# A change to a kernel

A Trainium2 kernel in Tile for eight cores. Each change is traced through the code before it is run; then its result is given, and at the end why.

## The inputs

From the reference program:

~~~python
kernel_name = 'mk_seq_preln_d1_jaxref_r8_8495e8'
~~~

The reference program's inputs, by name, type and shape, before any split over the cores:

~~~text
L0_attn_x: bfloat16 [4, 1024, 256]
L0_attn_z: bfloat16 [4, 256, 256]
L0_attn_W_bc: bfloat16 [128, 256]
L0_attn_W_dt: bfloat16 [256, 64]
L0_attn_b_dt: bfloat16 [256]
L0_attn_A_log: bfloat16 [256, 32]
L0_attn_D_param: bfloat16 [256]
L0_ffn_conv_w: bfloat16 [256, 2]
L0_ffn_Wq: bfloat16 [256, 128]
L0_ffn_Wk: bfloat16 [256, 128]
L0_ffn_Wv: bfloat16 [256, 256]
L0_ffn_Wg: bfloat16 [256, 256]
L0_ffn_router_w: bfloat16 [16, 16, 2]
L0_ffn_Wout: bfloat16 [256, 256]
~~~

## The kernel

This version passes the check below.

~~~python
import math
from contextlib import ExitStack
import concourse.bass as bass
from concourse import mybir
from concourse.libnrt import (
    PhysicalAddress,
    get_dma_mask_from_physical,
    logical_to_physical_core_id,
)
F32 = mybir.dt.float32
BF = mybir.dt.bfloat16
HF = mybir.dt.float16
OP = mybir.AluOpType
ACT = mybir.ActivationFunctionType
AX = mybir.AxisListType
ENG = mybir.EngineType
GROUPS = [list(range(8))]
EPS = 1e-5
NG = 32
KC = 6
def input_shard_spec():
    return {
        "L0_attn_x": (("core_a", "core_b"), None, None),
        "L0_attn_W_dt": ("hbm", None),
        "L0_attn_b_dt": ("hbm",),
        "L0_attn_A_log": ("hbm", None),
        "L0_attn_D_param": ("hbm",),
    }
def kernel(tc, ins, outs):
    nc = tc.nc
    V, S, G, T = nc.vector, nc.scalar, nc.gpsimd, nc.tensor
    out = outs[0]
    x = ins["L0_attn_x"]
    with ExitStack() as st:
        P = st.enter_context(tc.tile_pool(name="cst", bufs=1))
        PS = st.enter_context(tc.tile_pool(name="ps", bufs=1, space=bass.MemoryType.PSUM))
        early = st.enter_context(ExitStack())
        F = early.enter_context(tc.tile_pool(name="front", bufs=1))
        L = early.enter_context(tc.tile_pool(name="loop", bufs=3))
        psf = st.enter_context(ExitStack())
        PF = psf.enter_context(tc.tile_pool(name="psf", bufs=1, space=bass.MemoryType.PSUM))
        st.enter_context(tc.manual_schedule(engines={ENG.PE, ENG.Activation, ENG.DVE, ENG.Pool, ENG.SP}))
        def bank(i, name, dt=F32):
            return (PS if i < 4 else PF).tile([128, 512 if dt == F32 else 1024], dt, name=name, tag=f"b{i}")
        yrecv = P.tile([128, 8, 128], F32, name="yrecv")
        PIECES = ((0, 2), (2, 3), (3, 4))
        evs = [P.tile([128, 8, 256 * (b - a)], BF, name=f"ev{a}") for a, b in PIECES]
        S.preload_act_table_set("natural_log_exp_and_others")
        xb = P.tile([128, 8, 256], BF, name="xb")
        xr = x[0].rearrange("(c p) d -> p c d", p=128)
        wbc = F.tile([128, 256], BF, name="wbc")
        wdt = F.tile([128, 64], BF, name="wdt")
        alog = F.tile([128, 32], BF, name="alog")
        bdr = F.tile([128, 2, 128], BF, name="bdr")
        nc.sync.dma_start(out=wbc[:], in_=ins["L0_attn_W_bc"][:, :])
        nc.scalar.dma_start(out=wdt[:], in_=ins["L0_attn_W_dt"][:, :])
        for j in range(4):
            (nc.sync if j % 2 == 0 else nc.scalar).dma_start(
                out=xb[:, 2 * j : 2 * j + 2], in_=xr[:, 2 * j : 2 * j + 2]
            )
        nc.scalar.dma_start(
            out=bdr[:, 0], in_=ins["L0_attn_b_dt"][:].unsqueeze(0).broadcast_to([128, 128])
        )
        nc.sync.dma_start(
            out=alog[:], in_=ins["L0_attn_A_log"][:, :]
        )
        nc.sync.dma_start(
            out=bdr[:, 1], in_=ins["L0_attn_D_param"][:].unsqueeze(0).broadcast_to([128, 128])
        )
        idb = F.tile([128, 128], BF, name="idb")
        idf = P.tile([128, 128], F32, name="idf")
        zer = F.tile([128, 512], HF, name="zer")
        G.memset(zer[:], 0.0)
        for t in (idb, idf):
            G.memset(t[:], 0.0)
            G.affine_select(
                out=t[:], in_=t[:], compare_op=OP.not_equal, fill=1.0, base=0,
                pattern=[[-1, 128]], channel_multiplier=1,
            )
        eps = P.tile([128, 1], F32, name="eps")
        G.memset(eps[:], EPS)
        off = (V.partition_id() % 2) * 128
        off_g = (G.partition_id() % 2) * 128
        idh = P.tile([128, 128], HF, name="idh")
        V.tensor_copy(out=idh[:], in_=idb[:])
        ktr = [F.tile([128, 1024], HF, name=f"kt{i}") for i in range(4)]
        for t in ktr:
            G.memset(t[:, 0:1], 0.0)
        wsum = F.tile([128, 1], F32, name="wsum")
        V.tensor_reduce(out=wsum[:], in_=wbc[:], axis=AX.X, op=OP.add)
        V.tensor_scalar(out=wsum[:], in0=wsum[:], scalar1=1.0 / 256, scalar2=None, op0=OP.mult)
        wcf = F.tile([128, 256], F32, name="wcf")
        V.tensor_scalar(out=wcf[:], in0=wbc[:], scalar1=wsum[:], scalar2=None, op0=OP.subtract)
        warm = bank(7, "warm")
        def spin(n):
            for _ in range(n):
                T.matmul(warm[:], zer[:, 0:128], zer[:], start=True, stop=True)
        spin(5)
        pw = bank(6, "pw", BF)
        pc = bank(4, "pc")
        pt = bank(5, "pt")
        T.transpose(pw[0:64, 0:128], wdt[:], idb[:])
        spin(1)
        wdtT = F.tile([64, 128], F32, name="wdtT")
        V.tensor_copy(out=wdtT[:], in_=pw[0:64, 0:128])
        for k in range(2):
            T.transpose(pt[:, 128 * k : 128 * k + 128], wcf[:, 128 * k : 128 * k + 128], idf[:])
        for k in range(2):
            T.matmul(
                pc[:, 128 * k : 128 * k + 128], wcf[0:64, 128 * k : 128 * k + 128], wdtT[:],
                start=True, stop=True,
            )
        wall = F.tile([128, 2, 2, 192], HF, name="wall")
        ptv = pt[:, 0:256].rearrange("p (k n) -> p k n", k=2)[:, :, 64:128]
        pcv = pc[:, 0:256].rearrange("p (k n) -> p k n", k=2)
        S.copy(out=wall[:, 0, :, 128:192], in_=ptv)
        S.copy(out=wall[:, 0, :, 0:128], in_=pcv)
        st6 = F.tile([128, 8, 6], F32, name="st6")
        mv = F.tile([128, 8, 2], F32, name="mv")
        v8 = F.tile([128, 8], F32, name="v8")
        lv = F.tile([128, 8], F32, name="lv")
        rstd = P.tile([128, 8], F32, name="rstd")
        r2 = F.tile([128, 8], F32, name="r2")
        std = F.tile([128, 8], F32, name="std")
        nmean = F.tile([128, 8], F32, name="nmean")
        def stats(cs):
            for c in cs:
                V.bn_stats(out=st6[:, c], in_=xb[:, c])
                if c:
                    V.bn_aggr(out=mv[:, c - 1], in_=st6[:, c - 1])
        stats((0, 1, 2, 3, 4))
        V.tensor_tensor(out=wall[:, 1, :, 0:128], in0=pcv, in1=wall[:, 0, :, 0:128], op=OP.subtract)
        V.tensor_tensor(out=wall[:, 1, :, 128:192], in0=ptv, in1=wall[:, 0, :, 128:192], op=OP.subtract)
        stats((5, 6, 7))
        V.bn_aggr(out=mv[:, 7], in_=st6[:, 7])
        V.tensor_scalar(out=v8[:], in0=mv[:, :, 1], scalar1=EPS, scalar2=None, op0=OP.add)
        V.tensor_scalar(out=nmean[:], in0=mv[:, :, 0], scalar1=-1.0, scalar2=None, op0=OP.mult)
        xT = F.tile([128, 2, 1024], BF, name="xT")
        for j in range(4):
            pk = PS.tile([128, 2, 512], BF, name=f"pk{j}", tag=f"b{j}")
            for c in (2 * j, 2 * j + 1):
                for k in range(2):
                    T.transpose(
                        pk[:, k, 128 * (c % 2) : 128 * (c % 2) + 128], xb[:, c, 128 * k : 128 * k + 128], idb[:]
                    )
            S.copy(out=xT[:, :, 256 * j : 256 * j + 256], in_=pk[:, :, 0:256])
            if j == 1:
                aneg = P.tile([128, 32], F32, name="aneg")
                S.activation(aneg[:], alog[:], ACT.Exp)
                S.mul(out=aneg[:], in_=aneg[:], mul=-1.0)
        S.activation(lv[:], v8[:], ACT.Ln)
        S.activation(rstd[:], lv[:], ACT.Exp, scale=-0.5)
        S.activation(r2[:], lv[:], ACT.Exp, scale=-1.0)
        S.preload_act_table(ACT.Softplus)
        pd = [bank((4, 5, 6, 7)[i], f"pd{i}") for i in range(4)]
        def pdv(c):
            return pd[c // 2][:, 128 * (c % 2) : 128 * (c % 2) + 128]
        def by_position(o, c, lo, hi):
            n = 0
            for a in range(2):
                for k in range(2):
                    T.matmul(
                        o, xT[:, k, 128 * c : 128 * c + 128], wall[:, a, k, lo:hi],
                        start=(n == 0), stop=(n == 3), skip_group_check=True,
                    )
                    n += 1
        for c in range(8):
            by_position(pdv(c), c, 0, 128)
        bct = F.tile([128, 8, 64], F32, name="bct")
        pbc = bank(0, "pbc")
        for c in range(8):
            by_position(pbc[:, 64 * c : 64 * c + 64], c, 128, 192)
        dtT = F.tile([128, 1024], F32, name="dtT")
        zd = F.tile([128, 8, 128], F32, name="zd")
        d32 = F.tile([128, 8, 128], F32, name="d32")
        xcr = F.tile([128, 8, 128], F32, name="xcr")
        duh = F.tile([128, 8, 128], HF, name="duh")
        cth = F.tile([128, 8, 32], HF, name="cth")
        ctT = F.tile([32, 1024], HF, name="ctT")
        dBs, dCs = {}, {}
        def diag(ds, g, col, n, name):
            ds[g] = L.tile([128, n, 128], HF, name=name)
            G.affine_select(
                out=ds[g][:], in_=bct[:, 0:n, col : col + 1].broadcast_to([128, n, 128]), compare_op=OP.is_equal,
                fill=0.0, base=0, pattern=[[0, n], [-1, 128]], channel_multiplier=1,
            )
        def diag_b(g):
            diag(dBs, g, g, 8, "dB")
        def diag_c(g):
            diag(dCs, g, 32 + g, KC, "dC")
        def centre(eng, off, c):
            eng.tensor_scalar(
                out=xcr[:, c], in0=xb[:, c, bass.ds(off, 128)], scalar1=nmean[:, c : c + 1],
                scalar2=r2[:, c : c + 1], op0=OP.add, op1=OP.mult,
            )
        ptd = [bank(2 + h, f"ptd{h}") for h in range(2)]
        for h in range(2):
            for c in range(4 * h, 4 * h + 4):
                V.scalar_tensor_tensor(
                    out=zd[:, c], in0=pdv(c), scalar=rstd[:, c : c + 1], in1=bdr[:, 0],
                    op0=OP.mult, op1=OP.add,
                )
            S.activation(d32[:, 4 * h : 4 * h + 4], zd[:, 4 * h : 4 * h + 4], ACT.Softplus)
            if h == 0:
                S.copy(out=bct[:], in_=pbc[:].rearrange("p (c n) -> p c n", c=8))
            for c in range(4):
                T.transpose(ptd[h][:, 128 * c : 128 * c + 128], d32[:, 4 * h + c], idf[:])
        S.preload_act_table(ACT.Exp)
        for c in range(6):
            centre(G, off_g, c)
        diag_b(0)
        diag_b(1)
        for c in range(6, 8):
            centre(V, off, c)
        V.tensor_copy(out=cth[:], in_=bct[:, :, 32:64])
        pct = bank(1, "pct", HF)
        for c in range(8):
            T.transpose(pct[0:32, 128 * c : 128 * c + 128], cth[:, c], idh[:])
        for h in range(2):
            cs = slice(4 * h, 4 * h + 4)
            V.tensor_tensor(out=duh[:, cs], in0=d32[:, cs], in1=xcr[:, cs], op=OP.mult)
        V.tensor_copy(out=ctT[:], in_=pct[0:32, :])
        psf.close()
        psw = st.enter_context(ExitStack())
        PW = psw.enter_context(
            tc.tile_pool(name="psw", bufs=2, space=bass.MemoryType.PSUM, reuse_waits="tile")
        )
        cbs, ats, wps, zs, kTs = {}, {}, {}, {}, {}
        def load_c(g):
            a = 128 * KC if g < NG - 1 else 0
            cbs[g] = L.tile([128, 1024 - a], HF, name="cb" if a else "cl", bufs=4 if a else 1)
            nc.sync.dma_start(
                out=cbs[g][:], in_=ctT[g : g + 1, a:1024].unsqueeze(1).broadcast_to([1, 128, 1024 - a])
            )
        def decay(g):
            ats[g] = L.tile([128, 1024], HF, name="at")
            S.activation(ats[g][:], dtT[:], ACT.Exp, scale=aneg[:, g : g + 1])
        def inject(g):
            wps[g] = PW.tile([128, 1024], F32, name="wp")
            for c in range(8):
                T.matmul(
                    wps[g][:, 128 * c : 128 * c + 128], duh[:, c], dBs[g][:, c], start=True, stop=True,
                    skip_group_check=True,
                )
        def scan(g):
            V.tensor_tensor_scan(
                out=ktr[g % 4][:, 1:1024], data0=wps[g][:, 0:1023], data1=ats[g][:, 1:1024], initial=0.0,
                op0=OP.add, op1=OP.mult,
            )
        def scan_half(g, h):
            k, a, b = ktr[g % 4], 512 * h, 512 * h + 512
            V.tensor_tensor_scan(
                out=k[:, max(a, 1) : b], data0=wps[g][:, max(a, 1) - 1 : b - 1], data1=ats[g][:, max(a, 1) : b],
                initial=k[:, a - 1 : a] if h else 0.0, op0=OP.add, op1=OP.mult,
            )
        def turn(g):
            pk = bank(2 + g % 2, f"kT{g}", HF)
            k = ktr[g % 4]
            for c in range(KC):
                T.transpose(pk[:, 128 * c : 128 * c + 128], k[:, 128 * c : 128 * c + 128], idh[:])
            kTs[g] = L.tile([128, KC, 128], HF, name="kTs")
            S.copy(out=kTs[g][:].rearrange("p c d -> p (c d)"), in_=pk[:, 0 : 128 * KC])
        def sums_turned(g):
            for c in range(KC):
                T.matmul(
                    yp[c // 4][:, 128 * (c % 4) : 128 * (c % 4) + 128], dCs[g][:, c], kTs[g][:, c],
                    start=False, stop=False, skip_group_check=True,
                )
        def read(g):
            a = 128 * KC
            zs[g] = L.tile([128, 1024], HF, name="z")
            (V if g % 2 == 0 else G).tensor_tensor(
                out=zs[g][:, a:1024], in0=ktr[g % 4][:, a:1024], in1=cbs[g][:], op=OP.mult
            )
        def sums(g, cs):
            for c in cs:
                T.matmul(
                    yp[c // 4][:, 128 * (c % 4) : 128 * (c % 4) + 128], zs[g][:, 128 * c : 128 * c + 128], idh[:],
                    start=False, stop=(g == NG - 1), skip_group_check=True,
                )
        load_c(0)
        load_c(1)
        load_c(2)
        inject(0)
        ats[0] = L.tile([128, 1024], HF, name="at")
        for h in range(2):
            S.activation(ats[0][:, 512 * h : 512 * h + 512], ptd[h][:], ACT.Exp, scale=aneg[:, 0:1])
        for h in range(2):
            S.copy(out=dtT[:, 512 * h : 512 * h + 512], in_=ptd[h][:])
        scan(0)
        decay(1)
        off_s = (S.partition_id() % 2) * 128
        inject(1)
        yp = [bank(r, f"yp{r}") for r in range(2)]
        for r in range(2):
            T.matmul(yp[r][:], zer[:, 0:128], zer[:], start=True, stop=False, skip_group_check=True)
        xce = F.tile([128, 8, 128], F32, name="xce")
        due = F.tile([128, 8, 128], F32, name="due")
        xst = F.tile([128, 8, 128], F32, name="xst")
        gbc = F.tile([128, 8, 32], F32, name="gbc")
        gt_ = F.tile([128, 8], F32, name="gt_")
        def own(step):
            if step == 0:
                pass
            elif step == 1:
                V.tensor_tensor(out=gbc[:], in0=bct[:, :, 0:32], in1=bct[:, :, 32:64], op=OP.mult)
                V.tensor_reduce(out=gt_[:], in_=gbc[:], axis=AX.X, op=OP.add)
                V.tensor_tensor(out=std[:], in0=v8[:], in1=rstd[:], op=OP.mult)
            elif 2 <= step < 6:
                cs = slice(2 * step - 4, 2 * step - 2)
                G.tensor_tensor(out=due[:, cs], in0=d32[:, cs], in1=xcr[:, cs], op=OP.mult)
            elif 6 <= step < 10:
                for c in (2 * step - 12, 2 * step - 11):
                    S.mul(out=due[:, c], in_=due[:, c], mul=gt_[:, c : c + 1])
                    S.mul(out=xce[:, c], in_=xcr[:, c], mul=v8[:, c : c + 1])
            elif 10 <= step < 14:
                cs = slice(2 * step - 20, 2 * step - 18)
                G.tensor_tensor(
                    out=xce[:, cs], in0=xce[:, cs], in1=bdr[:, 1].unsqueeze(1).broadcast_to([128, 2, 128]),
                    op=OP.mult,
                )
                for c in (2 * step - 20, 2 * step - 19):
                    S.mul(out=xst[:, c], in_=xb[:, c, bass.ds(off_s, 128)], mul=std[:, c : c + 1])
            elif 14 <= step < 22:
                c = step - 14
                sl = slice(128 * (c % 4), 128 * (c % 4) + 128)
                for t in (due, xce, xst):
                    T.matmul(yp[c // 4][:, sl], idf[:], t[:, c], start=False, stop=False, skip_group_check=True)
        wk = P.tile([128, 2, 128], BF, name="wk")
        wv = P.tile([128, 2, 256], BF, name="wv")
        wq = P.tile([128, 2, 128], BF, name="wq")
        wg = P.tile([128, 2, 256], BF, name="wg")
        wo = P.tile([128, 2, 256], BF, name="wo")
        rw = P.tile([128, 256, 2], BF, name="rw")
        cwb = P.tile([128, 2, 2], BF, name="cwb")
        cwf = P.tile([128, 2, 2], F32, name="cwf")
        wgp = P.tile([128, 2, 16, 16], BF, name="wgp")
        wkr = P.tile([128, 4, 2, 128], HF, name="wkr")
        wkl = P.tile([128, 4, 2, 128], HF, name="wkl")
        rc = P.tile([128, 3, 64, 4], F32, name="rc")
        rs = P.tile([128, 3, 64, 4], F32, name="rs")
        xr_ = P.tile([128, 3, 32, 2, 4], F32, name="xr_")
        mask = P.tile([128, 4, 4, 16], F32, name="mask")
        def wload(t, key):
            nc.sync.dma_start(out=t[:], in_=ins[key][:, :].rearrange("(k p) n -> p k n", p=128))
        def load_ffn_a():
            wload(wk, "L0_ffn_Wk")
            wload(wv, "L0_ffn_Wv")
            nc.sync.dma_start(
                out=rw[:].rearrange("p d r -> p (d r)"),
                in_=ins["L0_ffn_router_w"][:, :, :].flatten().unsqueeze(0).broadcast_to([128, 512]),
            )
            nc.sync.dma_start(out=cwb[:], in_=ins["L0_ffn_conv_w"][:, :].rearrange("(k p) r -> p k r", p=128))
        def load_ffn_b():
            wload(wq, "L0_ffn_Wq")
            wload(wg, "L0_ffn_Wg")
            wop = ins["L0_ffn_Wout"][:, :].rearrange("(h e) n -> e h n", e=16)
            for k in range(2):
                nc.sync.dma_start(out=wo[:, k], in_=wop[8 * k : 8 * k + 8])
        def prep_steps():
            S.copy(out=cwf[:], in_=cwb[:])
            yield
            S.copy(out=wkr[:, 0], in_=wk[:])
            yield
            for k in range(2):
                S.copy(out=wgp[:, k], in_=wg[:, k].rearrange("p (h e) -> p e h", e=16))
                yield
            wk3 = wk[:].rearrange("p k (h i) -> p (k h) i", i=4)
            for dl in range(3):
                for i in range(4):
                    ang = (dl + 1) / 10000.0 ** (i / 4.0)
                    S.mul(out=rc[:, dl, :, i], in_=wk3[:, :, i], mul=math.cos(ang))
                    yield
                    S.mul(out=rs[:, dl, :, i], in_=wk3[:, :, i], mul=math.sin(ang))
                    yield
        prep = prep_steps()
        for g in range(NG):
            if 3 <= g + 3 < NG:
                load_c(g + 3)
            if 0 < g < NG - 1:
                scan(g)
            if g:
                turn(g - 1)
            if g + 2 < NG:
                decay(g + 2)
            if g:
                read(g - 1)
            if g + 2 < NG:
                diag_b(g + 2)
            if g < NG - 1:
                diag_c(g)
            if 2 <= g + 1 < NG:
                inject(g + 1)
            own(g)
            if g:
                sums_turned(g - 1)
                sums(g - 1, range(KC, 8))
            if g == 2:
                load_ffn_a()
            if g == 4:
                load_ffn_b()
            if g == 11:
                cc = st.enter_context(
                    tc.collective(replica_groups=GROUPS, shared_outs=[yrecv[:]] + [e[:] for e in evs], sems=4)
                )
            if g >= 12:
                for _ in range(2):
                    next(prep, None)
        last = NG - 1
        z = zs[last] = L.tile([128, 1024], HF, name="z")
        def read_last(eng, a, b):
            eng.tensor_tensor(out=z[:, a:b], in0=ktr[last % 4][:, a:b], in1=cbs[last][:, a:b], op=OP.mult)
        scan_half(last, 0)
        read_last(G, 0, 384)
        read_last(V, 384, 512)
        scan_half(last, 1)
        read_last(V, 512, 1024)
        S.preload_act_table_set("natural_log_exp_and_others")
        ysend = P.tile([128, 8, 128], F32, name="ysend")
        for h in range(2):
            sums(last, range(4 * h, 4 * h + 4))
            for c in range(4 * h, 4 * h + 4):
                o_, i_ = ysend[:, c], yp[h][:, 128 * (c % 4) : 128 * (c % 4) + 128]
                if c in (4, 5, 6):
                    V.tensor_scalar(out=o_, in0=i_, scalar1=rstd[:, c : c + 1], scalar2=None, op0=OP.mult)
                else:
                    S.mul(out=o_, in_=i_, mul=rstd[:, c : c + 1])
        inc = cc.remote_dma_broadcast_einops(
            yrecv[:], ysend[:], remote_sem=cc.sems[0], rearrange="R P S F -> S P R F"
        )
        cc.wait_inc(cc.sems[0], inc, acquire=[yrecv[:]])
        x1 = yrecv[:].rearrange("p (l f) d -> p l (f d)", l=4)
        early.close()
        psw.close()
        PF = st.enter_context(tc.tile_pool(name="psz", bufs=1, space=bass.MemoryType.PSUM, reuse_waits="tile"))
        Q = st.enter_context(tc.tile_pool(name="tail", bufs=1, reuse_waits="tile"))
        kb = [bank(4 + l, f"kb{l}") for l in range(4)]
        def spin2(n, o=None):
            for _ in range(n):
                T.matmul((o or kb[3])[:], idh[:], wv[:].rearrange("p k n -> p (k n)"), start=True, stop=True)
        spin2(24)
        for _ in prep:
            pass
        def rotate(dl):
            c4 = rc[:, dl].rearrange("p (h r) i -> p h r i", r=2)
            s4 = rs[:, dl].rearrange("p (h r) i -> p h r i", r=2)
            G.tensor_tensor(out=xr_[:, dl, :, 0], in0=c4[:, :, 0], in1=s4[:, :, 1], op=OP.add)
            G.tensor_tensor(out=xr_[:, dl, :, 1], in0=c4[:, :, 1], in1=s4[:, :, 0], op=OP.subtract)
            xf = xr_[:, dl].rearrange("p h r i -> p (h r i)")
            hf = wkr[:, dl + 1].rearrange("p k n -> p (k n)")
            S.copy(out=hf, in_=xf)
            G.tensor_tensor(out=wkl[:, dl + 1].rearrange("p k n -> p (k n)"), in0=xf, in1=hf, op=OP.subtract)
        rotate(0)
        rotate(1)
        rd = Q.tile([128, 256], F32, name="rd")
        V.tensor_tensor(out=rd[:], in0=rw[:, :, 0], in1=rw[:, :, 1], op=OP.subtract)
        wvr = Q.tile([128, 2, 256], F32, name="wvr")
        V.tensor_tensor(out=wvr[:], in0=wv[:], in1=rd[:].unsqueeze(1).broadcast_to([128, 2, 256]), op=OP.mult)
        wdf = Q.tile([128, 2, 16], F32, name="wdf")
        wvm = Q.tile([128, 32], F32, name="wvm")
        wv3 = wv[:].rearrange("p k (h e) -> p (k h) e", e=16)
        V.tensor_reduce(out=wvm[:], in_=wv3, axis=AX.X, op=OP.add)
        V.tensor_reduce(
            out=wdf[:].rearrange("p k h -> p (k h)"),
            in_=wvr[:].rearrange("p k (h e) -> p (k h) e", e=16), axis=AX.X, op=OP.add,
        )
        V.tensor_scalar(out=wvm[:], in0=wvm[:], scalar1=1.0 / 16, scalar2=None, op0=OP.mult)
        wd = Q.tile([128, 2, 16], HF, name="wd")
        V.tensor_copy(out=wd[:], in_=wdf[:])
        wvc = Q.tile([128, 2, 16, 16], HF, name="wvc")
        for k in range(2):
            V.tensor_tensor(
                out=wvc[:, k].rearrange("p e h -> p h e"), in0=wv3[:, 16 * k : 16 * k + 16],
                in1=wvm[:, 16 * k : 16 * k + 16].unsqueeze(2).broadcast_to([128, 16, 16]), op=OP.subtract,
            )
        s26 = Q.tile([128, 4, 6], F32, name="s26")
        mv2 = Q.tile([128, 4, 2], F32, name="mv2")
        rs2 = Q.tile([128, 4], F32, name="rs2")
        for l in range(4):
            V.bn_stats(out=s26[:, l], in_=x1[:, l])
            if l:
                V.bn_aggr(out=mv2[:, l - 1], in_=s26[:, l - 1])
        V.bn_aggr(out=mv2[:, 3], in_=s26[:, 3])
        lv2 = Q.tile([128, 4], F32, name="lv2")
        S.activation(lv2[:], mv2[:, :, 1], ACT.Ln, bias=eps[:])
        S.activation(rs2[:], lv2[:], ACT.Exp, scale=-0.5)
        xn = Q.tile([128, 4, 256], F32, name="xn")
        for l in range(4):
            V.tensor_scalar(
                out=xn[:, l], in0=x1[:, l], scalar1=mv2[:, l, 0:1], scalar2=rs2[:, l : l + 1],
                op0=OP.subtract, op1=OP.mult,
            )
        S.preload_act_table(ACT.Silu)
        G.memset(mask[:], 0.0)
        for l in range(4):
            G.memset(mask[:, l, 0 : l + 1], 1.0)
        m0 = Q.tile([128, 2, 384], F32, name="m0")
        xcv = Q.tile([128, 2, 512], F32, name="xcv")
        xs = Q.tile([128, 2, 512], F32, name="xs")
        xsT = Q.tile([128, 2, 2, 512], HF, name="xsT")
        px = [bank(k, f"px{k}") for k in range(2)]
        for l in range(4):
            for k in range(2):
                T.transpose(
                    px[k][:, 128 * l : 128 * l + 128], xn[:, l, 128 * k : 128 * k + 128], idf[:]
                )
        spin2(12)
        S.mul(out=m0[:, 0], in_=px[0][:, 0:384], mul=cwf[:, 0, 0:1])
        S.mul(out=xcv[:, 0, 0:128], in_=px[0][:, 0:128], mul=cwf[:, 0, 1:2])
        for o_, i_, tap in ((m0[:, 1], px[1][:, 0:384], 0), (xcv[:, 1, 0:128], px[1][:, 0:128], 1)):
            V.tensor_scalar(out=o_, in0=i_, scalar1=cwf[:, 1, tap : tap + 1], scalar2=None, op0=OP.mult)
        for k in range(2):
            V.scalar_tensor_tensor(
                out=xcv[:, k, 128:512], in0=px[k][:, 128:512], scalar=cwf[:, k, 1:2], in1=m0[:, k],
                op0=OP.mult, op1=OP.add,
            )
        for k in range(2):
            S.activation(xsT[:, 0, k], xcv[:, k], ACT.Silu)
        for k in range(2):
            S.activation(xs[:, k], xcv[:, k], ACT.Silu)
            V.tensor_tensor(out=xsT[:, 1, k], in0=xs[:, k], in1=xsT[:, 0, k], op=OP.subtract)
        rotate(2)
        def proj(o, l, *terms, first=True, last=True):
            n, end = 0, 2 * len(terms) - 1
            for a, w_ in terms:
                for k in range(2):
                    T.matmul(
                        o, xsT[:, a, k, 128 * l : 128 * l + 128], w_(k), start=(first and n == 0),
                        stop=(last and n == end), skip_group_check=True,
                    )
                    n += 1
        def keys(l, m, part):
            dl = l - m
            hi = lambda k: wkr[:, dl, k]
            terms = [[(0, hi)], [(1, hi)]]
            if dl:
                terms[0].append((0, lambda k: wkl[:, dl, k]))
            proj(kb[l][:, 128 * m : 128 * m + 128], m, *terms[part], first=part == 0 and m == 0, last=part == 1)
        pdl = bank(3, "pdl")[:, 0:64]
        pq = bank(2, "pq")
        pv = [bank(i, f"pv{i}") for i in range(2)]
        for l in range(4):
            proj(pdl[:, 16 * l : 16 * l + 16], l, (0, lambda k: wd[:, k]))
        for l in range(4):
            proj(
                pv[l // 2][:, 256 * (l % 2) : 256 * (l % 2) + 256], l,
                (0, lambda k: wvc[:, k].rearrange("p e h -> p (e h)")),
            )
        for part in range(2):
            for l in range(4):
                proj(
                    pq[:, 128 * l : 128 * l + 128], l, (part, lambda k: wq[:, k]), first=part == l == 0,
                    last=part == 1,
                )
            for l in range(2):
                for m in range(l + 1):
                    keys(l, m, part)
        for l in range(2, 4):
            for m in range(l + 1):
                for part in range(2):
                    keys(l, m, part)
        q = Q.tile([128, 4, 128], F32, name="q")
        th = Q.tile([128, 64], F32, name="th")
        vv = Q.tile([128, 4, 256], HF, name="vv")
        sg = Q.tile([128, 4, 256], HF, name="sg")
        S.activation(th[:], pdl, ACT.Abs)
        S.activation(th[:], th[:], ACT.Tanh, scale=0.5)
        S.activation(q[:].rearrange("p l d -> p (l d)"), pq[:], ACT.Silu)
        for i in range(2):
            S.copy(out=vv[:, 2 * i : 2 * i + 2].rearrange("p l d -> p (l d)"), in_=pv[i][:])
        rt = Q.tile([128, 4, 16], F32, name="rt")
        eq = Q.tile([128, 4, 4, 16], F32, name="eq")
        cnt = Q.tile([128, 4, 16], F32, name="cnt")
        inv = Q.tile([128, 4, 16], F32, name="inv")
        ws = Q.tile([128, 4, 16], F32, name="ws")
        ew = Q.tile([128, 4, 4, 16], F32, name="ew")
        V.tensor_scalar(out=rt[:].rearrange("p l h -> p (l h)"), in0=pdl, scalar1=0.0, scalar2=None, op0=OP.is_ge)
        V.tensor_tensor(
            out=eq[:], in0=rt[:].unsqueeze(1).broadcast_to([128, 4, 4, 16]),
            in1=rt[:].unsqueeze(2).broadcast_to([128, 4, 4, 16]), op=OP.is_equal,
        )
        G.tensor_tensor(out=eq[:], in0=eq[:], in1=mask[:], op=OP.mult)
        G.tensor_tensor(out=cnt[:], in0=eq[:, :, 0], in1=eq[:, :, 1], op=OP.add)
        G.tensor_tensor(out=inv[:], in0=eq[:, :, 2], in1=eq[:, :, 3], op=OP.add)
        G.tensor_tensor(out=cnt[:], in0=cnt[:], in1=inv[:], op=OP.add)
        prod = Q.tile([128, 4, 4, 128], F32, name="prod")
        qk = Q.tile([128, 4, 4, 16], F32, name="qk")
        wgt = Q.tile([128, 4, 4, 16], HF, name="wgt")
        wvt = Q.tile([128, 10, 16, 16], HF, name="wvt")
        sq = Q.tile([128, 4, 256], F32, name="sq")
        var = Q.tile([128, 4, 16], F32, name="var")
        rso = Q.tile([128, 4, 16], HF, name="rso")
        grs = Q.tile([128, 4, 16, 16], HF, name="grs")
        gt = Q.tile([128, 4, 256], HF, name="gt")
        gT = Q.tile([128, 4, 2, 128], HF, name="gT")
        fin = Q.tile([128, 1024], BF, name="fin")
        po = {}
        def scores(l):
            n = l + 1
            V.tensor_tensor(
                out=prod[:, l, 0:n], in0=kb[l][:, 0 : 128 * n].rearrange("p (m d) -> p m d", d=128),
                in1=q[:, l : l + 1].broadcast_to([128, n, 128]), op=OP.mult,
            )
            V.tensor_reduce(
                out=qk[:, l, 0:n].rearrange("p m h -> p (m h)"),
                in_=prod[:, l, 0:n].rearrange("p m (h e) -> p (m h) e", e=8), axis=AX.X, op=OP.add,
            )
        def mix(l):
            n = l + 1
            b0 = l * (l + 1) // 2
            V.scalar_tensor_tensor(
                out=wgt[:, l, 0:n], in0=qk[:, l, 0:n], scalar=0.5 * 8.0 ** -0.5, in1=ew[:, l, 0:n],
                op0=OP.mult, op1=OP.mult,
            )
            V.tensor_tensor(
                out=wvt[:, b0 : b0 + n],
                in0=vv[:, 0:n].rearrange("p m (e h) -> p m e h", h=16),
                in1=wgt[:, l, 0:n].unsqueeze(2).broadcast_to([128, n, 16, 16]), op=OP.mult,
            )
            po[l] = bank((0, 1, 4, 5)[l], f"po{l}")[:, 0:256]
            for m in range(n):
                T.matmul(
                    po[l], idh[:], wvt[:, b0 + m].rearrange("p e h -> p (e h)"), start=(m == 0), stop=(m == l),
                    skip_group_check=True,
                )
        def square(l):
            S.activation(sq[:, l], po[l], ACT.Square, scale=0.25)
        def variance(l):
            V.tensor_reduce(
                out=var[:, l], in_=sq[:, l].rearrange("p (e h) -> p h e", h=16), axis=AX.X, op=OP.add
            )
        lv3 = Q.tile([128, 4, 16], F32, name="lv3")
        def norm(a, b):
            sl = slice(a, b)
            S.activation(lv3[:, sl], var[:, sl], ACT.Ln, bias=eps[:])
            S.activation(rso[:, sl], lv3[:, sl], ACT.Exp, scale=-0.5)
        def gate(l):
            V.tensor_tensor(
                out=grs[:, l], in0=sg[:, l].rearrange("p (e h) -> p e h", h=16),
                in1=rso[:, l].unsqueeze(1).broadcast_to([128, 16, 16]), op=OP.mult,
            )
            V.tensor_tensor(
                out=gt[:, l], in0=po[l], in1=grs[:, l].rearrange("p e h -> p (e h)"), op=OP.mult,
            )
        def send(i):
            a, b = PIECES[i]
            for arm in tc.SwitchCoreId([ENG.Pool, ENG.SP]):
                me = arm.logical % 8
                cores = [logical_to_physical_core_id(arm.logical - me + r, arm.node_id_4) for r in range(8)]
                to = PhysicalAddress.from_phys(cores[0], node_id=arm.node_id_4)
                masks = [get_dma_mask_from_physical(c, cores[0]) for c in cores]
                if me:
                    cc.remote_dma(
                        evs[i][:, me], fin[:, 256 * a : 256 * b], remote_sem=cc.sems[1 + i], pid=to.pnc,
                        routing_id=to.rid, dma_engine_mask=masks[me],
                    )
                else:
                    for l in range(a, b):
                        nc.sync.dma_start(out=out[l, 0:128], in_=fin[:, 256 * l : 256 * l + 256])
                    cc.wait_inc(
                        cc.sems[1 + i], sum(m.bit_count() for m in masks[1:]), acquire=[evs[i][:]]
                    )
                    for l in range(a, b):
                        nc.sync.dma_start(
                            out=out[l, 128:1024].rearrange("(c p) d -> p c d", p=128),
                            in_=evs[i][:, 1:8, 256 * (l - a) : 256 * (l - a) + 256],
                        )
        pg = [bank(2 + i, f"pg{i}") for i in range(2)]
        for l in range(4):
            proj(
                pg[l // 2][:, 256 * (l % 2) : 256 * (l % 2) + 256], l,
                (0, lambda k: wgp[:, k].rearrange("p e h -> p (e h)")),
            )
        for i in range(2):
            S.activation(sg[:, 2 * i : 2 * i + 2].rearrange("p l d -> p (l d)"), pg[i][:], ACT.Silu)
        scores(0)
        V.reciprocal(out=inv[:], in_=cnt[:])
        V.scalar_tensor_tensor(
            out=ws[:], in0=th[:].rearrange("p (l h) -> p l h", l=4), scalar=1.0, in1=inv[:], op0=OP.add, op1=OP.mult
        )
        G.tensor_tensor(
            out=ew[:], in0=eq[:], in1=ws[:].unsqueeze(2).broadcast_to([128, 4, 4, 16]), op=OP.mult
        )
        scores(1)
        def flip(l0, n, b1):
            pgt = bank(b1, f"pgt{l0}", HF)
            for l in range(l0, l0 + n):
                for k in range(2):
                    c0 = 256 * (l - l0) + 128 * k
                    T.transpose(pgt[:, c0 : c0 + 128], gt[:, l, 128 * k : 128 * k + 128], idh[:])
            S.copy(out=gT[:, l0 : l0 + n].rearrange("p l k t -> p (l k t)"), in_=pgt[:, 0 : 256 * n])
        def project(l0, n, b2):
            pf = bank(b2, f"pf{l0}")
            for l in range(l0, l0 + n):
                for k in range(2):
                    T.matmul(
                        pf[:, 256 * (l - l0) : 256 * (l - l0) + 256], gT[:, l, k], wo[:, k], start=(k == 0),
                        stop=(k == 1), skip_group_check=True,
                    )
            return pf
        def add(l0, n, pf):
            V.tensor_tensor(
                out=fin[:, 256 * l0 : 256 * (l0 + n)], in0=pf[:, 0 : 256 * n],
                in1=x1[:, l0 : l0 + n].rearrange("p l d -> p (l d)"), op=OP.add,
            )
        warm2 = bank(3, "warm2")
        scores(2)
        mix(0)
        square(0)
        mix(1)
        square(1)
        spin2(7, warm2)
        S.preload_act_table_set("natural_log_exp_and_others")
        scores(3)
        variance(0)
        variance(1)
        norm(0, 2)
        mix(2)
        square(2)
        gate(0)
        gate(1)
        flip(0, 2, 6)
        pf = project(0, 2, 7)
        mix(3)
        variance(2)
        norm(2, 3)
        square(3)
        add(0, 2, pf)
        send(0)
        gate(2)
        variance(3)
        norm(3, 4)
        flip(2, 1, 2)
        gate(3)
        flip(3, 1, 3)
        pf2 = project(2, 1, 0)
        pf3 = project(3, 1, 1)
        add(2, 1, pf2)
        send(1)
        add(3, 1, pf3)
        send(2)
~~~

## The check

Each version is built for the chip and then run in the instruction-level simulator with its race detector on. The run must end, and the outputs must be finite and agree with the reference within bounds. A version can fail by a data race, a semaphore race, a deadlock, NaN or inf, wrong values, a read of memory that it has not written, or a refusal by the build. The simulator fills memory that was never written with NaN and refuses most reads of bytes that still belong to an earlier tile. Tile gives a tile its slot at its first write; tiles of one tag take their slots in the order in which the code first writes them, while other ready work may be reordered; a deadlock over slots is found when the kernel is built.

## Change 1, to the kernel above

~~~diff
--- before.py
+++ after.py
@@ -476,15 +476,16 @@
         s26 = Q.tile([128, 4, 6], F32, name="s26")
         mv2 = Q.tile([128, 4, 2], F32, name="mv2")
         rs2 = Q.tile([128, 4], F32, name="rs2")
-        for l in range(4):
-            V.bn_stats(out=s26[:, l], in_=x1[:, l])
-            if l:
-                V.bn_aggr(out=mv2[:, l - 1], in_=s26[:, l - 1])
-        V.bn_aggr(out=mv2[:, 3], in_=s26[:, 3])
         lv2 = Q.tile([128, 4], F32, name="lv2")
-        S.activation(lv2[:], mv2[:, :, 1], ACT.Ln, bias=eps[:])
-        S.activation(rs2[:], lv2[:], ACT.Exp, scale=-0.5)
         xn = Q.tile([128, 4, 256], F32, name="xn")
+        for h in range(2):
+            sl = slice(2 * h, 2 * h + 2)
+            for l in (2 * h, 2 * h + 1):
+                V.bn_stats(out=s26[:, l], in_=x1[:, l])
+            for l in (2 * h, 2 * h + 1):
+                V.bn_aggr(out=mv2[:, l], in_=s26[:, l])
+            S.activation(lv2[:, sl], mv2[:, sl, 1], ACT.Ln, bias=eps[:])
+            S.activation(rs2[:, sl], lv2[:, sl], ACT.Exp, scale=-0.5)
         for l in range(4):
             V.tensor_scalar(
                 out=xn[:, l], in0=x1[:, l], scalar1=mv2[:, l, 0:1], scalar2=rs2[:, l : l + 1],
@@ -518,7 +519,6 @@
             S.activation(xsT[:, 0, k], xcv[:, k], ACT.Silu)
         for k in range(2):
             S.activation(xs[:, k], xcv[:, k], ACT.Silu)
-            V.tensor_tensor(out=xsT[:, 1, k], in0=xs[:, k], in1=xsT[:, 0, k], op=OP.subtract)
         rotate(2)
         def proj(o, l, *terms, first=True, last=True):
             n, end = 0, 2 * len(terms) - 1
@@ -541,11 +541,6 @@
         pv = [bank(i, f"pv{i}") for i in range(2)]
         for l in range(4):
             proj(pdl[:, 16 * l : 16 * l + 16], l, (0, lambda k: wd[:, k]))
-        for l in range(4):
-            proj(
-                pv[l // 2][:, 256 * (l % 2) : 256 * (l % 2) + 256], l,
-                (0, lambda k: wvc[:, k].rearrange("p e h -> p (e h)")),
-            )
         for part in range(2):
             for l in range(4):
                 proj(
@@ -555,19 +550,27 @@
             for l in range(2):
                 for m in range(l + 1):
                     keys(l, m, part)
-        for l in range(2, 4):
-            for m in range(l + 1):
-                for part in range(2):
-                    keys(l, m, part)
+        for l in range(4):
+            proj(
+                pv[l // 2][:, 256 * (l % 2) : 256 * (l % 2) + 256], l,
+                (0, lambda k: wvc[:, k].rearrange("p e h -> p (e h)")),
+            )
+        pg = [bank(2 + i, f"pg{i}") for i in range(2)]
+        for l in (2, None, 3):
+            if l is None:
+                for g in range(4):
+                    proj(
+                        pg[g // 2][:, 256 * (g % 2) : 256 * (g % 2) + 256], g,
+                        (0, lambda k: wgp[:, k].rearrange("p e h -> p (e h)")),
+                    )
+            else:
+                for m in range(l + 1):
+                    for part in range(2):
+                        keys(l, m, part)
         q = Q.tile([128, 4, 128], F32, name="q")
         th = Q.tile([128, 64], F32, name="th")
         vv = Q.tile([128, 4, 256], HF, name="vv")
         sg = Q.tile([128, 4, 256], HF, name="sg")
-        S.activation(th[:], pdl, ACT.Abs)
-        S.activation(th[:], th[:], ACT.Tanh, scale=0.5)
-        S.activation(q[:].rearrange("p l d -> p (l d)"), pq[:], ACT.Silu)
-        for i in range(2):
-            S.copy(out=vv[:, 2 * i : 2 * i + 2].rearrange("p l d -> p (l d)"), in_=pv[i][:])
         rt = Q.tile([128, 4, 16], F32, name="rt")
         eq = Q.tile([128, 4, 4, 16], F32, name="eq")
         cnt = Q.tile([128, 4, 16], F32, name="cnt")
@@ -575,6 +578,10 @@
         ws = Q.tile([128, 4, 16], F32, name="ws")
         ew = Q.tile([128, 4, 4, 16], F32, name="ew")
         V.tensor_scalar(out=rt[:].rearrange("p l h -> p (l h)"), in0=pdl, scalar1=0.0, scalar2=None, op0=OP.is_ge)
+        S.activation(th[:], pdl, ACT.Abs)
+        S.activation(th[:], th[:], ACT.Tanh, scale=0.5)
+        for k in range(2):
+            V.tensor_tensor(out=xsT[:, 1, k], in0=xs[:, k], in1=xsT[:, 0, k], op=OP.subtract)
         V.tensor_tensor(
             out=eq[:], in0=rt[:].unsqueeze(1).broadcast_to([128, 4, 4, 16]),
             in1=rt[:].unsqueeze(2).broadcast_to([128, 4, 4, 16]), op=OP.is_equal,
@@ -583,12 +590,17 @@
         G.tensor_tensor(out=cnt[:], in0=eq[:, :, 0], in1=eq[:, :, 1], op=OP.add)
         G.tensor_tensor(out=inv[:], in0=eq[:, :, 2], in1=eq[:, :, 3], op=OP.add)
         G.tensor_tensor(out=cnt[:], in0=cnt[:], in1=inv[:], op=OP.add)
+        S.activation(q[:].rearrange("p l d -> p (l d)"), pq[:], ACT.Silu)
+        for i in range(2):
+            S.copy(out=vv[:, 2 * i : 2 * i + 2].rearrange("p l d -> p (l d)"), in_=pv[i][:])
+        for i in range(2):
+            S.activation(sg[:, 2 * i : 2 * i + 2].rearrange("p l d -> p (l d)"), pg[i][:], ACT.Silu)
+        S.preload_act_table_set("natural_log_exp_and_others")
         prod = Q.tile([128, 4, 4, 128], F32, name="prod")
         qk = Q.tile([128, 4, 4, 16], F32, name="qk")
         wgt = Q.tile([128, 4, 4, 16], HF, name="wgt")
         wvt = Q.tile([128, 10, 16, 16], HF, name="wvt")
-        sq = Q.tile([128, 4, 256], F32, name="sq")
-        var = Q.tile([128, 4, 16], F32, name="var")
+        sq = Q.tile([128, 4, 256], BF, name="sq")
         rso = Q.tile([128, 4, 16], HF, name="rso")
         grs = Q.tile([128, 4, 16, 16], HF, name="grs")
         gt = Q.tile([128, 4, 256], HF, name="gt")
@@ -625,10 +637,16 @@
                 )
         def square(l):
             S.activation(sq[:, l], po[l], ACT.Square, scale=0.25)
+        idn = Q.tile([128, 128], BF, name="idn")
+        G.tensor_copy(out=idn[:], in_=idh[:])
+        warm2 = bank(3, "warm2")
+        var = bank(2, "var")[:, 0:64].rearrange("p (l h) -> p l h", l=4)
         def variance(l):
-            V.tensor_reduce(
-                out=var[:, l], in_=sq[:, l].rearrange("p (e h) -> p h e", h=16), axis=AX.X, op=OP.add
-            )
+            for e in range(16):
+                T.matmul(
+                    var[:, l], idn[:], sq[:, l, 16 * e : 16 * e + 16], start=(e == 0), stop=(e == 15),
+                    skip_group_check=True,
+                )
         lv3 = Q.tile([128, 4, 16], F32, name="lv3")
         def norm(a, b):
             sl = slice(a, b)
@@ -665,23 +683,6 @@
                             out=out[l, 128:1024].rearrange("(c p) d -> p c d", p=128),
                             in_=evs[i][:, 1:8, 256 * (l - a) : 256 * (l - a) + 256],
                         )
-        pg = [bank(2 + i, f"pg{i}") for i in range(2)]
-        for l in range(4):
-            proj(
-                pg[l // 2][:, 256 * (l % 2) : 256 * (l % 2) + 256], l,
-                (0, lambda k: wgp[:, k].rearrange("p e h -> p (e h)")),
-            )
-        for i in range(2):
-            S.activation(sg[:, 2 * i : 2 * i + 2].rearrange("p l d -> p (l d)"), pg[i][:], ACT.Silu)
-        scores(0)
-        V.reciprocal(out=inv[:], in_=cnt[:])
-        V.scalar_tensor_tensor(
-            out=ws[:], in0=th[:].rearrange("p (l h) -> p l h", l=4), scalar=1.0, in1=inv[:], op0=OP.add, op1=OP.mult
-        )
-        G.tensor_tensor(
-            out=ew[:], in0=eq[:], in1=ws[:].unsqueeze(2).broadcast_to([128, 4, 4, 16]), op=OP.mult
-        )
-        scores(1)
         def flip(l0, n, b1):
             pgt = bank(b1, f"pgt{l0}", HF)
             for l in range(l0, l0 + n):
@@ -703,36 +704,42 @@
                 out=fin[:, 256 * l0 : 256 * (l0 + n)], in0=pf[:, 0 : 256 * n],
                 in1=x1[:, l0 : l0 + n].rearrange("p l d -> p (l d)"), op=OP.add,
             )
-        warm2 = bank(3, "warm2")
+        scores(0)
+        scores(1)
+        V.reciprocal(out=inv[:], in_=cnt[:])
+        V.scalar_tensor_tensor(
+            out=ws[:], in0=th[:].rearrange("p (l h) -> p l h", l=4), scalar=1.0, in1=inv[:], op0=OP.add, op1=OP.mult
+        )
+        G.tensor_tensor(
+            out=ew[:], in0=eq[:], in1=ws[:].unsqueeze(2).broadcast_to([128, 4, 4, 16]), op=OP.mult
+        )
         scores(2)
         mix(0)
         square(0)
+        variance(0)
         mix(1)
         square(1)
-        spin2(7, warm2)
-        S.preload_act_table_set("natural_log_exp_and_others")
+        variance(1)
         scores(3)
-        variance(0)
-        variance(1)
         norm(0, 2)
         mix(2)
         square(2)
+        variance(2)
         gate(0)
         gate(1)
         flip(0, 2, 6)
         pf = project(0, 2, 7)
         mix(3)
-        variance(2)
         norm(2, 3)
         square(3)
+        variance(3)
         add(0, 2, pf)
         send(0)
         gate(2)
-        variance(3)
         norm(3, 4)
-        flip(2, 1, 2)
+        flip(2, 1, 3)
         gate(3)
-        flip(3, 1, 3)
+        flip(3, 1, 6)
         pf2 = project(2, 1, 0)
         pf3 = project(3, 1, 1)
         add(2, 1, pf2)
~~~

### Trace

**1. Hunks in diff order.**
- 476: the LayerNorm statistics are split into halves `h`. `s26`, `mv2`, `lv2`, `rs2` are written by slices.
- 518: the V subtract that writes `xsT[:, 1, k]` leaves the place after the `xs` activation.
- 541 and 555: the `pv` projections (banks 0, 1) move after the `pq` and low `keys` loops. The `pg` projections (tags b2, b3) are issued between `keys` for l=2 and l=3. The early `th`, `q`, `vv` activations are removed.
- 575: `th` reappears after `rt`, and then the two `xsT[:, 1, k]` subtracts.
- 583: `q`, `vv`, `sg` and a table preload follow the `cnt` work. `sq` becomes BF and the SBUF `var` goes away.
- 625: `idn` is new, `warm2` moves up, `var` becomes a PSUM tile on b2, and `variance` becomes 16 matmuls.
- 665 and 703: the `pg`/`sg` and `scores` blocks move. `spin2(7, warm2)` and the old preload go. The flips use banks 6, 3, 6.

**2. Statistics halves.** For h=0, `bn_stats` fills `s26[:, 0]` and `s26[:, 1]`, `bn_aggr` fills `mv2[:, 0]` and `mv2[:, 1]`, and Ln reads `mv2[:, 0:2, 1]`, writing `lv2[:, 0:2]`. Exp then writes `rs2[:, 0:2]`. For h=1 the slice is 2:4. The later loop reads `mv2[:, l, 0:1]` and `rs2[:, l : l + 1]` for l=0..3, all written above it. `eps` is written at the front by `G.memset(eps[:], EPS)`. Nothing is lost.

**3. Does anything read `xsT[:, 1, k]` before its new write?** The writers of `xsT` in code order are these:
- `S.activation(xsT[:, 0, k], xcv[:, k], ACT.Silu)` for k=0 and 1. This covers index 0 of the second dimension only.
- `V.tensor_tensor(out=xsT[:, 1, k], in0=xs[:, k], in1=xsT[:, 0, k], op=OP.subtract)`, now placed after the `th` activations.

The tile is `xsT = Q.tile([128, 2, 2, 512], HF, ...)`, and no memset or other writer of index 1 appears.

The readers are inside `proj`: `T.matmul(o, xsT[:, a, k, 128 * l : 128 * l + 128], w_(k), ...)`, with `a` taken from the term. `proj` issues at the call; it is not a deferred generator.

Running the calls in order:
- `pdl`, l=0..3: a=0. Written.
- part=0: `pq` with `(part, ...)`, so a=0. `keys(0,0,0)`, `keys(1,0,0)`, `keys(1,1,0)` use `terms[0]`, a=0. Written.
- part=1, l=0: `proj(pq[:, 0:128], 0, (1, lambda k: wq[:, k]))`. The first matmul reads `xsT[:, 1, 0, 0:128]`.

At this point the code has issued no write of `xsT[:, 1, ...]`. The subtract comes after the `pq`, `keys`, `pv`, `pg` and `rt` lines.

**4. Could the dependency tracker place the subtract first?** Tile records read-after-write, write-after-read and write-after-write edges from the access history as each instruction is traced. When the part=1 matmul is traced, that history holds only writes of index 0, so the matmul receives no edge from the subtract. When the subtract is traced, it meets earlier reads of the same bytes, which gives a write-after-read edge: V waits for the matmuls. The edge therefore forces the wrong order, and no schedule that respects it puts the write first.

**5. What do those bytes hold?** `Q` opens after `early.close()`, so its tiles take space freed by `front` and `loop`, or space not used before. `xsT` received its slot at its index-0 writes, and its index-1 half has had no write under this tile. The bytes are an earlier tile's leavings or never-written NaN. The check refuses the first as a read, and the second is likewise a read of unwritten memory. The readers are `pq` at part 1 for l=0..3, `keys` part 1 for l=0,1, then every `keys(l, m, 1)` for l=2,3. All eight cores execute them.

**6. Do the moved banks stop the run before that read?** `pg[0]` takes b2, whose `pq` tile has its last reader, `S.activation(q..., pq[:], ACT.Silu)`, later in the code. Tile gives `pg[0]` its slot at its first write, after `pq` is released. On S the order is Abs, Tanh, `q`, `vv`, `sg`. Abs needs `pdl` and `q` needs `pq`, both finished by earlier PE work, and neither needs `pg`. `pg[1]` takes b3 after `rt` and Abs have read `pdl`. On V, `rt` stands before the subtract, and the subtract waits only on PE reads. PE waits on S and V, and those two can proceed up to the release, so no cycle is visible. In any case the part=1 `pq` matmuls stand ahead of every `pg` matmul on PE.

**7. `pv` on banks 0 and 1.** These follow `px`, whose readers (`m0`, `xcv`, transposes) are all issued earlier. They use a=0 terms. The `vv` copies read them afterwards. Ordered.

**8. `variance` on PE.** The lhsT is `idn` (BF, [128,128], copied by G from `idh` in SBUF) and rhs is `sq[:, l, 16 * e : 16 * e + 16]` in BF, written by `square(l)` before each call. The output is `var[:, l]`, 16 fp32 columns of b2. e=0 has `start`; e=15 closes. Each group of 16 ends before the next group's `start`, so clearing the bank's bits breaks no open sum, and the data of closed groups stays. Ln reads `var[:, sl]` on S, which may read PSUM. With the `(e h)` layout, summing over e at a fixed h matches the old reduce. BF rounding of the squares is averaged over 16 terms and does not threaten the bounds.

**9. Later banks.** `var` follows `pg0`, which `sg` has read. `warm2` is no longer written, so it takes no slot. `pgt2` takes b3 after `pg1`. `pgt0` takes b6 after `scores(2)` has read `kb[2]`, and `pgt3` follows on b6 once the `gT` copy has read `pgt0`. `pf0` takes b7 after `scores(3)`. None of these comes before the read in step 3.

**10. Weighing.** The low half of the split activation is read by PE in the part=1 `pq` projection before its only writer is issued, on every schedule. NaN or wrong scores would be a consequence of that read, so the read itself is met first. The bank moves show no earlier stop. Forecast: the run is refused at a read of `xsT[:, 1, ...]` bytes that this tile has not written.

Verdict before the run: it reads memory that it has not written, or goes out of bounds (chance of passing: 3 in 100).

### Result

The version read memory that it had not written, or went out of bounds.

~~~text
concourse.bass_interp.WorkerFailure: Worker process crashed during simulation: 1 (exit code 1), 2 (exit code 1), 3 (exit code 1), 4 (exit code 1), 5 (exit code 1), 6 (exit code 1), 7 (exit code 1), 8 (exit code 1)
Worker 1 raised RuntimeError: Attempt to read data for sbuf tensor xsT_1771 (id: 271) accessed memory that's potentially conflicting with
- dtT_313 (line 173, id: 39)
(The other workers' errors are in this exception's `raised`, and on stderr.)
~~~

## Trying a fix

Step 3 holds: the unwritten read of `xsT[:, 1, k]` is the refusal on `xsT_1771` (id 271). The conflicting owner, `dtT_313` (line 173, id 39), is the freed `front` tile whose bytes step 5 expected. The subtracts must be issued before part 1; their old loop supplies that.

~~~diff
--- before.py
+++ after.py
@@ -520,4 +520,5 @@
         for k in range(2):
             S.activation(xs[:, k], xcv[:, k], ACT.Silu)
+            V.tensor_tensor(out=xsT[:, 1, k], in0=xs[:, k], in1=xsT[:, 0, k], op=OP.subtract)
         rotate(2)
         def proj(o, l, *terms, first=True, last=True):
@@ -581,6 +582,4 @@
         S.activation(th[:], pdl, ACT.Abs)
         S.activation(th[:], th[:], ACT.Tanh, scale=0.5)
-        for k in range(2):
-            V.tensor_tensor(out=xsT[:, 1, k], in0=xs[:, k], in1=xsT[:, 0, k], op=OP.subtract)
         V.tensor_tensor(
             out=eq[:], in0=rt[:].unsqueeze(1).broadcast_to([128, 4, 4, 16]),
~~~

Each part 1 matmul now gets a read-after-write edge from the subtract, whose inputs the Silu activations write earlier. No tile or byte is added, and the failing version already built. What the first fault may hide is later: `pg` reusing the banks of `pq` and `pdl`, the PSUM `var` sums, and bf16 squares. Their releases and groups trace cleanly, and the rounding looks small, so a pass is likely. Chance of passing: 91 in 100.

The patched version passed the check.

The simulator run confirms that restoring the subtracts cures the unwritten read and that no second fault was hidden; the patched version was not run on a chip. Between V and PE, no wait is added beyond what the reads need. The patch gives up one part of the change: on V, `rt` no longer comes ahead of the subtracts. Issuing `rt` and then both subtracts after the `pdl` loop would be another place to mend. The two hunks ran only together.

## Why change 1 failed

A tile's read depends only on writes issued before it in the code. A write issued later is made to wait for that read and cannot supply it. The rule comes from Tile's tracking of accesses as each instruction is traced. Before the change, the subtract stood in the `xs` loop, ahead of every `proj` call. On a chip, by the code, the matmuls would take leftover bytes as the low part (not run).

The trace in hindsight. The forecast was right, and steps 3 and 4 decided it. Step 5 left open whether the bytes were an earlier tile's or unwritten; the message settles that for the reported read. Two details were false, and neither touched the forecast. Step 7 counts the transposes among the readers of `px`, but they write it; its readers are the instructions that fill `m0` and `xcv`. Step 6 says that the subtract waits only on PE reads, but it also waits for S to write `xs` and `xsT[:, 0, k]`. The failing version reached simulation, so the build had found no slot deadlock, as step 6 expected. The failing run did not test the moved banks and `variance` matmuls of steps 8 and 9; the patched version keeps those lines and passed.

To carry over. When a producer is moved down past matmul calls, list each call that reads its slice, including those that select it through a loop variable such as `part`, and check that the write is issued before the first of them.
